# A change to a kernel

A Trainium2 kernel in raw Bass. Each change is traced through the code before it is run; then its result is given, and at the end why.

## The inputs

From the reference program:

~~~python
kernel_name = 'mk_adaln_attn_ffn_d1_seqx_r8_84e520'
~~~

The reference program's inputs, by name, type and shape:

~~~text
x: float32 [32, 32, 512]
itok_B_78_3631: int32 [32]
itok_Bx16_0_63: int32 [32, 16]
itok_B_207_1644: int32 [32]
L0_cond_log_dt: float32 [32]
L0_cond_C: float32 [32, 64, 2]
L0_cond_log_A_real: float32 [32, 64]
L0_cond_A_imag: float32 [32, 64]
L0_cond_D: float32 [32]
L0_attn_w_qkv: float32 [6144, 512]
L0_attn_w_dense: float32 [512, 4096]
L0_cond2_Wq: float32 [4096, 512]
L0_cond2_Wk: float32 [1024, 512]
L0_cond2_Wv: float32 [1024, 512]
L0_cond2_Wo: float32 [512, 4096]
L0_cond2_q_norm_w: float32 [128]
L0_cond2_k_norm_w: float32 [128]
L0_cond2_k_cache: float32 [64, 32, 8, 128]
L0_cond2_v_cache: float32 [64, 32, 8, 128]
L0_ffn_lora_A: float32 [8, 16, 512]
L0_ffn_lora_B: float32 [8, 512, 16]
L0_ffn_W: float32 [512, 512]
L0_ffn_bias: float32 [512]
L0_ffn_lora_weights: float32 [8]
~~~

## The kernel

This version passes the check below. Parts that the changes do not touch are left out, as marked.

~~~python
from contextlib import ExitStack
import numpy as np
import concourse.bass as bass
from concourse import mybir
F32 = mybir.dt.float32
F32R = mybir.dt.float32r
I32 = mybir.dt.int32
ALU = mybir.AluOpType
ACT = mybir.ActivationFunctionType
X = mybir.AxisListType.X
P = 128
B, S, E = 32, 32, 512
TOK = B * S
EC = E // P
TT = TOK // P
HALF = TOK // 2
HQ, HK, D = 32, 8, 128
# ... lines 18 to 43 left out
I_STEPS, J_STEPS = 16, 32
# ... lines 45 to 58 left out
C_COLS = C_RUNPOS + 1
# ... lines 60 to 81 left out
class Chain:
    def __init__(self, eng, sem):
        self.eng, self.sem, self.n = eng, sem, 0
    def __call__(self, instruction):
        self.n += 1
        instruction.then_inc(self.sem, 1)
        self.eng.wait_ge(self.sem, self.n)
# ... lines 89 to 109 left out
class Weights:
    def __init__(self, ctx, nc):
        self.raw = ctx.enter_context(nc.sbuf_tensor("w_raw", [P, 2, EC, 5 * D], F32))
        self.hi = ctx.enter_context(nc.sbuf_tensor("w_hi", [P, 2, EC, 5 * D], F32R))
        self.lo = ctx.enter_context(nc.sbuf_tensor("w_lo", [P, 2, EC, 5 * D], F32R))
HG = 8
GROUPS = S // HG
NA = ANG - 2
TOEP = 7
KERNELS_AFTER = {2: 5, 3: 11}
def ssm_conv(nc, io, cst, x_res, y_hi, y_lo, weights, space):
    with ExitStack() as ctx:
        sb = lambda name, shape, dt=F32: ctx.enter_context(nc.sbuf_tensor(name, shape, dt))
        ps = lambda name, shape: ctx.enter_context(nc.psum_tensor(name, shape, F32))
        sem = lambda name: ctx.enter_context(nc.semaphore(name))
# ... lines 125 to 131 left out
        ang = sb("ang", [P, S, NA])
# ... lines 133 to 189 left out
        def _(sp):
            sp.dma_start(modes[:, :, :].rearrange("p i h -> p (i h)"), io["modes"]).then_inc(modes_in, 16)
            sp.dma_start(cst[:, :], io["cst"]).then_inc(cst_in, 16)
# ... lines 193 to 198 left out
            sp.dma_start(x_res[:, :, :], io["xT"].rearrange("(c p) n -> p c n", p=P)).then_inc(x_in, 16)
# ... lines 200 to 242 left out
        def _(act):
# ... lines 244 to 250 left out
            nc.scalar.activation(step_ang[:, :, :], step_ang[:, :, :], ACT.Sin).then_inc(step_sines_ready, 1)
            def take_kernel(g):
                act.wait_ge(kern_done, g + 1)
                nc.scalar.activation(group(kern, g).rearrange("i h j -> i (h j)"), p_kern[:, g, 0:HG * J_STEPS],
                                     ACT.Copy).then_inc(kern_taken, 1)
            for g in range(GROUPS):
                act.wait_ge(angles_ready, g + 1)
                nc.scalar.activation(group(ang, g), group(ang, g), ACT.Sin).then_inc(sines_ready, 1)
                take_kernel(g)
            act.wait_ge(v_weights_in, 32)
            for q in range(S // 4):
                act.wait_ge(y_ready, q + 1)
                nc.scalar.activation(four_heads(y_hi[:, :, :], q), four_heads(y_flat, q), ACT.Copy).then_inc(hi_ready, 1)
                if q < EC:
                    for n, c in v_pieces(q):
                        nc.scalar.activation(weights.hi[:, n, c, 0:E], weights.raw[:, n, c, 0:E], ACT.Copy).then_inc(v_weights_hi, 1)
# ... lines 267 to 358 left out
        def _(pe):
            def kernels(g):
                pe.wait_ge(coef_ready, g + 1)
                for h in range(HG):
                    last = pe.matmul(p_kern[:, g, h * J_STEPS:(h + 1) * J_STEPS], coef[:, g * HG + h, :],
                                     ang[:, g * HG + h, 2 * I_STEPS:NA], start=True, stop=True)
                last.then_inc(kern_done, 1)
            def convolve(s):
# ... lines 367 to 369 left out
                for d in range(EC):
                    last = pe.matmul(p_conv[:, s // 4 % 2, s % 4, :, :], toep[:, s % TOEP, d * P:(d + 1) * P],
                                     u_rev[:, EC - 1 - d:2 * EC - 1 - d, s, :], start=(d == 0 and s % 4 == 0), stop=(d == EC - 1),
                                     skip_group_check=True)
                last.then_inc(conv_done, 1)
# ... lines 375 to 387 left out
def gqa(nc, io, cst, x_res, y_hi, y_lo, weights, tables):
    with ExitStack() as ctx:
        sb = lambda name, shape, dt=F32: ctx.enter_context(nc.sbuf_tensor(name, shape, dt))
        sem = lambda name: ctx.enter_context(nc.semaphore(name))
        w_raw, w_hi, w_lo = weights.raw[:, 0], weights.hi[:, 0], weights.lo[:, 0]
# ... lines 393 to 398 left out
        v_out = sb("v_out", [P, 2, E])
# ... lines 400 to 407 left out
        w_in = sem("w_in")
# ... lines 409 to 415 left out
        v_stored = [sem(f"v_stored{i}") for i in range(2)]
# ... lines 417 to 442 left out
        v_rows = io["v_attn"].rearrange("(t p) n -> p t n", p=P)
# ... lines 444 to 449 left out
        def _(sp):
            sp.dma_start(w_raw[:, :, 0:E], w_qkv[:, :, 0:E]).then_inc(w_in, 16)
            sp.dma_start(w_raw[:, :, E:5 * D], w_qkv[:, :, HQ * D:HQ * D + D]).then_inc(w_in, 16)
            sp.dma_start(wd_raw[:, :, :], w_dense[:, 0:G, :]).then_inc(wd_in, 16)
            for t in range(VT):
                sp.wait_ge(proj_taken, t + 1)
                sp.dma_start(v_rows[:, t % TT, t // TT * E:(t // TT + 1) * E], v_out[:, t % 2, :]).then_inc(v_stored[t % 2], 16)
            for i in range(2):
                sp.wait_ge(v_stored[i], 16 * VT // 2)
            def body(k, first, last):
                q_col, k_col, v_col = sp.snap(k * (G * D) + G * D), sp.snap(k * D + (HQ + 1) * D), sp.snap(k * D)
                d_row = sp.snap(k * G + G)
                if not first:
                    sp.wait_ge(val_done, 2 * k)
                sp.dma_start(v_nat[:, :, :], v_rows[:, :, bass.ds(v_col, D)]).then_inc(v_in, 16)
                if last:
                    sp.wait_ge(w_lo_ready, EC * HK)
                    sp.dma_start(weights.raw[:, 0, :, 0:E], w_next[:, :, 0:E]).then_inc(w_next_in, 16)
                    sp.wait_ge(wd_lo_ready, G * HK)
                    sp.dma_start(weights.raw[:, 1, :, 0:E], w_next[:, :, E:2 * E]).then_inc(w_next_in, 16)
                else:
                    sp.wait_ge(w_lo_ready, EC * (k + 1))
                    sp.dma_start(w_raw[:, :, 0:E], w_qkv[:, :, bass.ds(q_col, E)]).then_inc(w_in, 16)
                    sp.dma_start(w_raw[:, :, E:5 * D], w_qkv[:, :, bass.ds(k_col, D)]).then_inc(w_in, 16)
                    sp.wait_ge(wd_lo_ready, G * (k + 1))
                    sp.dma_start(wd_raw[:, :, :], w_dense[:, bass.ds(d_row, G), :]).then_inc(wd_in, 16)
# ... lines 476 to 479 left out
        def _(act):
            def split_w(k):
                act.wait_ge(w_in, 32 * k + 32)
                act.wait_ge(proj_done, TT if isinstance(k, int) and k == 0 else k * QT + VT)
                nc.scalar.activation(w_hi[:, :, :], w_raw[:, :, :], ACT.Copy).then_inc(w_hi_ready, 1)
            def split_next():
                act.wait_ge(w_next_in, 16)
                act.wait_ge(proj_done, VT + HK * QT)
                nc.scalar.activation(w_hi[:, :, 0:E], w_raw[:, :, 0:E], ACT.Copy).then_inc(w_hi_ready, 1)
            for t in range(VT):
# ... lines 490 to 492 left out
                if t >= 2:
                    act.wait_ge(v_stored[t % 2], 16 * (t // 2))
                nc.scalar.activation(v_out[:, t % 2, :], p_proj[:, t % 2, :], ACT.Copy).then_inc(proj_taken, 1)
# ... lines 496 to 498 left out
            def split_values(k, hf):
                act.wait_ge(val_done, 2 * k + hf + 1)
                for j in range(4):
                    nc.scalar.activation(pick(o_hi, hf, j), p_val[:, j, :, :].rearrange("p bg (g s) -> p bg g s", s=S),
                                         ACT.Copy).then_inc(o_hi_ready, 1)
            def split_wd(k):
# ... lines 505 to 509 left out
                for c in range(G):
                    nc.scalar.activation(wd_hi[:, c, :], wd_raw[:, c, :], ACT.Copy).then_inc(wd_hi_ready, 1)
            def body(k, first, last):
                for i in range(QT):
                    act.wait_ge(proj_done, k * QT + VT + i + 1)
                    hf, head = i // (G + 1), i % (G + 1)
                    if head < G:
                        to = q_t[:, hf * B // 2:(hf + 1) * B // 2, head, :]
                    else:
                        to = k_t[:, hf * HALF:(hf + 1) * HALF].rearrange("p (b s) -> p b s", s=S)
                    nc.scalar.activation(to, p_proj[:, i % 2, :].rearrange("p (b s) -> p b s", s=S), ACT.Copy).then_inc(proj_taken, 1)
# ... lines 521 to 541 left out
            for i in range(OT):
                act.wait_ge(out_added, (HK - 1) * OT + i + 3)
                at = slice(i // EC * HALF, (i // EC + 1) * HALF)
                nc.scalar.activation(y_hi[:, i % EC, at], x_res[:, i % EC, at], ACT.Copy).then_inc(x_hi_ready, 1)
        @block.vector
        def _(v):
# ... lines 548 to 582 left out
            def split_w(k, c):
# ... lines 584 to 586 left out
                v.tensor_tensor(w_lo[:, c, cols], w_raw[:, c, cols], w_hi[:, c, cols].bitcast(F32), ALU.subtract).then_inc(w_lo_ready, 1)
# ... lines 588 to 628 left out
            def split_x(i):
                v.wait_ge(x_hi_ready, i + 1)
                at = slice(i // EC * HALF, (i // EC + 1) * HALF)
                v.tensor_tensor(y_lo[:, i % EC, at], x_res[:, i % EC, at], y_hi[:, i % EC, at].bitcast(F32), ALU.subtract).then_inc(x_lo_ready, 1)
# ... lines 633 to 638 left out
        def _(pe):
# ... lines 640 to 648 left out
            def product_tile(k, i, between=lambda: None, final=False):
# ... lines 650 to 656 left out
                to = slice(i % EC * P, (i % EC + 1) * P)
# ... lines 658 to 673 left out
            def values(k, hf, first):
                if hf == 0:
                    pe.wait_ge(v_in, 16 * k + 16)
                pe.wait_ge(turned, 2 * k + hf + 1)
                if not (first and hf == 0):
                    pe.wait_ge(o_lo_ready, 8 * k + 4 * hf)
                for n in range(B // 2):
                    bg, j = n // 4, n % 4
                    rows = slice(S * j, S * j + S)
                    mm = pe.matmul(p_val[:, j, bg, :], v_nat[rows, hf * 4 + bg, :], probs_t[rows, hf, bg, :],
                                   start=True, stop=True)
                mm.then_inc(val_done, 1)
# ... lines 686 to 715 left out
def _loop(eng, start, end, body):
    with eng.Fori(start, end) as i:
        body(i)
QKV_CHUNKS = (HQ + 2 * HK) * D // E
LAG = 3
class PageTables:
    def __init__(self, ctx, nc):
        sb = lambda name, shape, dt=F32: ctx.enter_context(nc.sbuf_tensor(name, shape, dt))
# ... lines 724 to 730 left out
        self.keys_0 = sb("keys_0", [P, NPP + 1, HK, S])
        self.own_len = sb("own_len", [P, TT], I32)
        self.norm_w = sb("norm_w", [P, 2, D])
        sem = lambda name: ctx.enter_context(nc.semaphore(name))
        self.table_in = sem("table_in")
# ... lines 736 to 745 stand in the diff
                                                        skip_runtime_bounds_check_because="make_rows bounds the table on the chip")[1]
    def load_keys(self, sp, numbers, which, keys, done, k_pages):
        for j in which:
            sp.dma_start(keys[:, j, :, :].rearrange("p h s -> p (h s)"),
                         k_pages[bass.ds(numbers[j], 1), :, :].rearrange("o d n -> (o d) n")).then_inc(done, 16)
# ... lines 751 to 762 left out
    def make_rows(self, v, cst):
        v.wait_ge(self.table_in, 32)
        v.tensor_copy(self.len_f[:, :], self.len_i[:, :]).then_inc(self.len_ready, 1)
        v.tensor_scalar(self.pages[:, :], self.pages[:, :], 0, PAGES - 1, ALU.max, ALU.min).then_inc(self.pages_ready, 1)
        v.wait_ge(self.pages_ready, 1)
        v.tensor_copy(self.pages_f[:, :], self.pages[:, :]).then_inc(self.pages_ready, 1)
        v.wait_ge(self.pages_ready, 2)
        pages = self.pages_f[:, :].rearrange("p (b n) -> p b n", b=B)
        v.tensor_tensor(pages, pages, bc(cst[:, C_RUNPAGE:C_RUNPAGE + NPP], 1, [P, B, NPP]), ALU.mult).then_inc(self.pages_ready, 1)
        v.wait_ge(self.pages_ready, 3)
        v.tensor_reduce(self.rows_f[:, :, :], self.pages_f[:, :].rearrange("p (b g n) -> p b g n", b=B, g=GATHERS), X, ALU.add).then_inc(self.pages_ready, 1)
        v.wait_ge(self.pages_ready, 4)
        v.tensor_scalar(self.rows[:, :, :], self.rows_f[:, :, :], float(PSIZE // RUN), cst[:, C_RUNPOS:C_RUNPOS + 1],
                        ALU.mult, ALU.add).then_inc(self.rows_ready, 1)
def cached_qkv(nc, io, cst, x_res, x_hi, x_lo, weights, tables):
    with ExitStack() as ctx:
        sb = lambda name, shape, dt=F32: ctx.enter_context(nc.sbuf_tensor(name, shape, dt))
        sem = lambda name: ctx.enter_context(nc.semaphore(name))
        w_raw, w_hi, w_lo = (a[:, :, :, 0:E] for a in (weights.raw, weights.hi, weights.lo))
        len_i, norm_w = tables.own_len, tables.norm_w
        pos = sb("pos", [P, TT])
        quarter = sb("quarter", [P, 2])
        ang = sb("ang3", [P, 2, TT, D // 2])
        turns = sb("turns3", [P, 2, TT, D // 2])
        rot = sb("rot", [P, 2, 2, TT, D])
        squares = sb("squares", [P, 4, 4])
        rms = sb("rms", [P, 4, 4])
        eps = sb("eps", [P, 1])
        inv_rms = sb("inv_rms", [P, 4, 4])
        squared = sb("squared", [P, 4, D])
# ... lines 793 to 799 stand in the diff
        len_in = tables.own_in
        x_kept = sem("x_kept")
        w_in = [sem(f"w3_in{i}") for i in range(2)]
        step_s = sem("rot_step")
        angles3 = sem("angles3")
        sines3 = sem("sines3")
        hi_piece = sem("hi_piece")
# ... lines 807 to 813 stand in the diff
        rotated = sem("rotated")
        turned = sem("turned3")
        staged = sem("staged")
        stored = tables.qk_stored
        w_all = io["w_vkq_t"].rearrange("(c p) n -> p c n", p=P)
        v_rows = io["v_new"].rearrange("(t p) n -> p t n", p=P)
# ... lines 820 to 827 stand in the diff
            def load_w(n, slot, col):
# ... lines 829 to 880 stand in the diff
                elif u == 0:
                    act.wait_ge(x_kept, 16 * EC)
                nc.scalar.activation(stage[:, i % 4, :, :, :].rearrange("p b h s -> p h b s"),
# ... lines 884 to 944 stand in the diff
            step(v.memset(eps[:, :], EPS))
            step(v.memset(quarter[:, 0:1], 0.25))
            step(v.memset(quarter[:, 1:2], 0.0))
            for f in range(2):
                step(v.tensor_tensor(ang[:, f, :, :], bc(pos[:, :], 2, [P, TT, D // 2]),
                                     bc(cst[:, C_INVF:C_INVF + D // 2], 1, [P, TT, D // 2]), ALU.mult))
# ... lines 951 to 959 stand in the diff
                        w = bc(norm_w[:, which, at], 1, [P, TT, D // 2])
# ... lines 961 to 967 stand in the diff
                v.wait_ge(inv_ready, u + 1)
                if not (isinstance(u, int) and u < 4):
                    v.wait_ge(turned, u - 3)
                for h in range(4):
                    inv = inv_rms[:, i % 4, h:h + 1]
                    head = p_tile[:, i % 4, h * D:(h + 1) * D]
                    v.scalar_tensor_tensor(out=part_a[:, i % 4, h, :], in0=head, scalar=inv, in1=rot[:, key, 0, i % TT, :],
                                           op0=ALU.mult, op1=ALU.mult)
# ... lines 976 to 988 stand in the diff
                t = m * PAIR + i
                if i % TT == 0 and not (isinstance(t, int) and t == 0):
                    pe.wait_ge(lo_piece, (2 * m + i // TT) * EC)
                if not (isinstance(t, int) and t < 4):
                    pe.wait_ge(tile_taken, t - 3)
                rows = slice(i % TT * P, (i % TT + 1) * P)
                for c in range(EC):
                    mm = three_pass(pe, p_tile[:, i % 4, :], x_hi[:, c, rows], x_lo[:, c, rows],
# ... lines 997 to 1022 stand in the diff
        self.hi = ctx.enter_context(nc.sbuf_tensor("wo_hi", [P, 2, G, E], F32R))
        self.lo = ctx.enter_context(nc.sbuf_tensor("wo_lo", [P, 2, G, E], F32R))
        self.out_stored = [ctx.enter_context(nc.semaphore(f"out_stored{i}")) for i in range(2)]
        self.head_0 = ctx.enter_context(nc.sbuf_tensor("o_head_0", [P, B, G * S], F32))
        self.p_val = ctx.enter_context(nc.psum_tensor("p4_val", [P, 4, E], F32))
# ... lines 1028 to 1039 left out
    def take_values(self, nc, act, outs, slot, after):
        act.wait_ge(self.new_done, after + 1)
        nc.scalar.activation(outs[:, slot, :].rearrange("p (f h n) -> p f h n", f=2, h=4),
                             self.p_val[:, :, 0:2 * P].rearrange("p h (f n) -> p f h n", f=2), ACT.Copy).then_inc(self.out_ready, 1)
# ... lines 1044 to 1046 left out
def cached_attention(nc, io, cst, x_res, wo, tables):
    with ExitStack() as ctx:
        sb = lambda name, shape, dt=F32: ctx.enter_context(nc.sbuf_tensor(name, shape, dt))
        sem = lambda name: ctx.enter_context(nc.semaphore(name))
# ... lines 1051 to 1060 left out
        probs = sb("probs4", [P, 8, KEYS])
# ... lines 1062 to 1073 left out
        kq_in = (tables.kq_in_0, sem("kq_in1"))
# ... lines 1075 to 1119 left out
        def _(sp):
# ... lines 1121 to 1124 left out
            def body(m, first):
                for slot in range(2):
                    b = 2 * m + slot
                    done = kq_in[slot]
                    if first and slot == 1:
                        for i in range(4):
                            sp.wait_ge(tables.qk_stored[i], QK_STORES)
                    if not (first and slot == 0):
                        numbers = tables.page_numbers(nc, b)
                    if not first:
                        sp.wait_ge(k_lo_ready, (b - 1) * SPLITS)
                    if not (first and slot == 0):
                        tables.load_new(sp, b, queries[:, slot, :], keys[slot], done, qk)
                        tables.load_keys(sp, numbers, range(NPP), keys[slot], done, k_pages)
# ... lines 1139 to 1144 stand in the diff
            _loop(sp, 1, B // 2, lambda m: body(m, False))
            sp.dma_start(wo.raw[:, :, :, :], io["w_o_t"][0:2 * G * P, :].rearrange("(s g p) n -> p s g n", s=2, p=P)).then_inc(wo_in, 16)
            store(B // 2 - 1, 0)
        @block.gpsimd
        def _(pool):
            v_flat = v_pages.rearrange("o (t r) n -> (o t) (r n)", r=RUN)
            def gather(to, rows, source, done):
                pool.indirect_dma_start(to, None, source, bass.IndirectOffsetOnAxis(ap=rows, axis=0)).then_inc(done, 16)
# ... lines 1153 to 1156 left out
            def body(m, first):
                for slot in range(2):
                    b = 2 * m + slot
                    if not first:
                        pool.wait_ge(val_done, (b - 1) * HK)
                    if not (first and slot == 0):
                        row = pool.snap(b) if not first else b
                        if not first:
                            hold_wait(0)
                        nc.gpsimd.tensor_copy(rows_now[:, slot, :], rows[:, bass.ds(row, 1), :].rearrange("p o n -> p (o n)")).then_inc(rows_placed, 1)
                        pool.wait_ge(rows_placed, b + 1)
                        hold_wait(1)
                    for n in range(GATHERS):
                        gather(vals[:, slot, n, :], rows_now[:, slot, n:n + 1], v_flat, vals_gathered[slot])
# ... lines 1171 to 1178 left out
        def _(act):
            def split_hi(m, i):
                r = m * RB + i
                slot, k = i // HK, i % HK
                if k == 0:
                    return
                if k == 1:
                    act.wait_ge(kq_in[slot], LOADS * m + LOADS)
                if not (isinstance(r, int) and r < 2):
                    act.wait_ge(scores_done, r - 1)
                if k in QUERY_AT:
                    nc.scalar.activation(q_hi[:, slot, QUERY_AT[k]], queries[:, slot, QUERY_AT[k]], ACT.Copy).then_inc(q_hi_ready, 1)
                nc.scalar.activation(k_hi[:, i % 2, :].rearrange("p (n s) -> p n s", s=S), keys[slot][:, :, k, :], ACT.Copy).then_inc(k_hi_ready, 1)
# ... lines 1192 to 1196 left out
            def take_turned(m, i):
# ... lines 1198 to 1201 left out
                nc.scalar.activation(probs_t[:, i % 2, :, :], p_turn[:, :, :], ACT.Copy).then_inc(turned_taken, 1)
            def gather_new(m, i):
                if i % NEW == NEW - 1:
# ... lines 1205 to 1209 left out
                    nc.scalar.activation(probs_n[:, q % 2, :, :], probs[:, q % 2 * NEW:(q % 2 + 1) * NEW, CACHE:KEYS],
                                         ACT.Copy).then_inc(new_gathered, 1)
            def take_turned_new(m, q):
# ... lines 1213 to 1216 left out
                nc.scalar.activation(probs_nt[:, q % 2, :], p_val[:, 0, (2 + q % 2) * P:(3 + q % 2) * P], ACT.Copy).then_inc(new_taken, 1)
            def take_values(m, slot):
                if not (isinstance(m, int) and m == 0):
                    act.wait_ge(out_stored[slot], 32 * m)
                wo.take_values(nc, act, outs, slot, 2 * m + slot)
            def late(m, i):
# ... lines 1223 to 1228 left out
            def body(m, first):
                for i in range(RB):
                    split_hi(m, i)
                    step_of(m, i - 4, first, gather_new)
                    step_of(m, i - 5, first, late)
                    step_of(m, i - 2, first, exponent)
                    step_of(m, i - 6, first, later)
            body(0, True)
            _loop(act, 1, B // 2, lambda m: body(m, False))
            for i in range(RB, RB + 6):
# ... lines 1239 to 1246 left out
                if RB < i <= RB + G:
                    act.wait_ge(wo_in, 16)
                    nc.scalar.activation(wo.hi[:, 0, i - RB - 1, :], wo.raw[:, 0, i - RB - 1, :], ACT.Copy).then_inc(wo_hi_ready, 1)
        @block.vector
        def _(v):
            v.memset(pool_carrier[:, :], 1.0).then_inc(carrier_ready, 1)
            v.wait_ge(tables.len_ready, 1)
# ... lines 1254 to 1257 left out
            def split_lo(m, i):
                slot, k = i // HK, i % HK
                if k == 0:
                    return
                if k in QUERY_AT:
                    v.wait_ge(q_hi_ready, 4 * m + 2 * slot + (1 if k == 1 else 2))
                    v.tensor_tensor(q_lo[:, slot, QUERY_AT[k]], queries[:, slot, QUERY_AT[k]],
                                    q_hi[:, slot, QUERY_AT[k]].bitcast(F32), ALU.subtract).then_inc(q_lo_ready, 1)
                v.wait_ge(k_hi_ready, splits_to(m, i))
                v.tensor_tensor(k_lo[:, i % 2, :].rearrange("p (n s) -> p n s", s=S), keys[slot][:, :, k, :],
                                k_hi[:, i % 2, :].rearrange("p (n s) -> p n s", s=S).bitcast(F32), ALU.subtract).then_inc(k_lo_ready, 1)
# ... lines 1269 to 1286 left out
            def body(m, first):
                for i in range(RB):
                    step_of(m, i - 2, first, mask_scores)
                    split_lo(m, i)
                    step_of(m, i - 3, first, normalise)
                    if i % HK == 0:
                        make_mask(m, i // HK)
# ... lines 1294 to 1308 left out
        def _(pe):
# ... lines 1310 to 1344 left out
            def values(m, i):
# ... lines 1346 to 1366 left out
            def body(m, first):
                for i in range(RB):
                    scores(m, i)
                    step_of(m, i - 3, first, transposes)
                    step_of(m, i - 4, first, values)
# ... lines 1372 to 1376 left out
def output_ffn(nc, io, x_res, wo):
    with ExitStack() as ctx:
        sb = lambda name, shape, dt=F32: ctx.enter_context(nc.sbuf_tensor(name, shape, dt))
        sem = lambda name: ctx.enter_context(nc.semaphore(name))
# ... lines 1381 to 1384 left out
        w_raw, w_hi, w_lo = wo.raw, wo.hi, wo.lo
# ... lines 1386 to 1394 left out
        w_in = [sem(f"w5_in{i}") for i in range(2)]
# ... lines 1396 to 1414 left out
        PAIRS = HK // 2
# ... lines 1416 to 1424 left out
        def _(sp):
# ... lines 1426 to 1430 left out
            for to, name in ((lora_a[:, :], "lora_a"), (lora_b[:, :], "lora_b_t")):
                sp.dma_start(to, io[name]).then_inc(ffn_in, 16)
# ... lines 1433 to 1436 left out
            def body(m, first, last):
                for slot in range(2):
                    k = 2 * m + slot
                    oc, wr = sp.snap(k * P + 2 * P), sp.snap(k * G + 2 * G)
                    if not (first and slot == 0):
                        sp.wait_ge(w_lo_ready, k)
                    sp.dma_start(w_raw[:, slot, :, :], w_o[:, bass.ds(wr, G), :]).then_inc(w_in[slot], 16)
                    sp.wait_ge(o_lo_ready, 2 * k + 1)
                    sp.dma_start(o_raw[slot][:, :, :], o_all[:, :, bass.ds(oc, P)]).then_inc(o_in[slot], 16)
            body(0, True, False)
            sp.dma_start(x_res[:, :, :], io["x_mid"].rearrange("(c p) n -> p c n", p=P)).then_inc(x_back, 16)
            _loop(sp, 1, PAIRS - 1, lambda m: body(m, False, False))
            rows = io["out_t"].rearrange("(c p) n -> p c n", p=P)
            for i in range(OT):
                sp.wait_ge(final_ready, i + 1)
                sp.dma_start(rows[:, i % EC, tokens[i // EC]], x_res[:, i % EC, tokens[i // EC]]).then_inc(final_out, 16)
            sp.wait_ge(final_out, 16 * OT)
        @block.scalar
        def _(act):
            def body(m, first, last):
                for slot in range(2):
                    k = 2 * m + slot
                    start = first and slot == 0
                    if not first:
                        act.wait_ge(w_in[slot], 16 * m)
# ... lines 1462 to 1464 left out
                    if not start:
                        nc.scalar.activation(w_hi[:, slot, :, :], w_raw[:, slot, :, :], ACT.Copy).then_inc(w_hi_ready, 1)
                        act.wait_ge(o_in[slot], 16 * (m + slot))
                    for hf in range(2):
# ... lines 1469 to 1475 left out
                        nc.scalar.activation(o_hi[:, halves[hf], :], o_raw[slot][:, halves[hf], :], ACT.Copy).then_inc(o_hi_ready, 1)
# ... lines 1477 to 1481 left out
            nc.scalar.activation(w_hi[:, 0, :, :], w_ffn[:, :, :], ACT.Copy).then_inc(ffn_hi_ready, 1)
            for i in range(OT):
# ... lines 1484 to 1486 left out
                nc.scalar.activation(y_part(o_hi, i), y3[:, i % EC, tokens[i // EC]], ACT.Copy).then_inc(y_hi_ready, 1)
        @block.gpsimd
        def _(pool):
            def split_lo(m, slot):
                pool.wait_ge(w_hi_ready, 2 * m + slot)
                nc.gpsimd.tensor_tensor(w_lo[:, slot, :, :], w_raw[:, slot, :, :], w_hi[:, slot, :, :].bitcast(F32),
                                        ALU.subtract).then_inc(w_lo_ready, 1)
            def body(m):
                for slot in range(2):
                    split_lo(m, slot)
# ... lines 1497 to 1499 left out
        def _(v):
# ... lines 1501 to 1513 left out
            def body(m, first, last):
                for slot in range(2):
                    k = 2 * m + slot
                    for i in range(OT):
# ... lines 1518 to 1525 left out
                        if last and slot == 1:
                            if i < EC:
                                v.wait_ge(ffn_hi_ready, 1)
                                v.tensor_tensor(w_lo[:, 0, i, :], w_ffn[:, i, :], w_hi[:, 0, i, :].bitcast(F32), ALU.subtract).then_inc(ffn_lo_ready, 1)
# ... lines 1530 to 1551 left out
        def _(pe):
            def body(m, first, last):
                for slot in range(2):
# ... lines 1555 to 1557 left out
                    for i in range(OT):
# ... lines 1559 to 1562 left out
                        to = slice(i % EC * P, (i % EC + 1) * P)
# ... lines 1564 to 1581 left out
            for i in range(OT):
# ... lines 1583 to 1587 left out
                for c in range(EC):
                    to = slice(i % EC * P, (i % EC + 1) * P)
                    mm = three_pass(pe, p_out[:, i % 4, :], w_hi[:, 0, c, to], w_lo[:, 0, c, to],
                                    y_part(o_hi, i // EC * EC + c), y_part(o_lo, i // EC * EC + c), c == 0, c == EC - 1)
                mm.then_inc(ffn_done, 1)
def layouts(inputs):
    def lay(a):
        return np.ascontiguousarray(a)
    x = np.asarray(inputs["x"])
# ... lines 1597 to 1602 stand in the diff
        "length": lay(inputs["itok_B_78_3631"]),
        "modes": lay(np.concatenate([np.stack([np.broadcast_to(np.asarray(inputs["L0_cond_log_dt"])[None, :], (N_MODES, S)),
                                               np.asarray(inputs["L0_cond_log_A_real"]).T, np.asarray(inputs["L0_cond_A_imag"]).T,
                                               c[..., 0].T, c[..., 1].T], axis=1).reshape(N_MODES, 5 * S)] * 2)),
# ... lines 1607 to 1613 stand in the diff
        "k_norm": lay(inputs["L0_cond2_k_norm_w"]),
        "k_pages": lay(np.asarray(inputs["L0_cond2_k_cache"]).transpose(0, 3, 2, 1).reshape(PAGES, D, HK * PSIZE)),
        "v_pages": lay(np.asarray(inputs["L0_cond2_v_cache"]).reshape(PAGES, PSIZE, HK * D)),
        "w_o_t": lay(np.asarray(inputs["L0_cond2_Wo"]).T),
        "lora_a": lay(np.asarray(inputs["L0_ffn_lora_A"]).reshape(LORA_N * RANK, E)),
        "lora_b_t": lay(np.asarray(inputs["L0_ffn_lora_B"]).transpose(0, 2, 1).reshape(LORA_N * RANK, E)),
        "lora_w": lay(inputs["L0_ffn_lora_weights"]),
        "w_ffn_t": lay(np.asarray(inputs["L0_ffn_W"]).T),
        "bias": lay(inputs["L0_ffn_bias"]),
        "cst": constants(),
    }
def build(nc, io):
    io["kpad"] = nc.dram_tensor("kpad", (S * (P + E),), F32, kind="Internal").ap()
    io["v_attn"] = nc.dram_tensor("v_attn", (TOK, HK * D), F32, kind="Internal").ap()
    io["v_new"] = nc.dram_tensor("v_new", (TOK, HK * D), F32, kind="Internal").ap()
    io["qk_new"] = nc.dram_tensor("qk_new", (B, D, (HK + HQ) * S), F32, kind="Internal").ap()
    io["x_mid"] = nc.dram_tensor("x_mid", (E, TOK), F32, kind="Internal").ap()
    io["o_new"] = nc.dram_tensor("o_new", (B, D, HQ * S), F32, kind="Internal").ap()
    with ExitStack() as ctx:
        cst = ctx.enter_context(nc.sbuf_tensor("cst", [P, C_COLS], F32))
        x_res = ctx.enter_context(nc.sbuf_tensor("x_res", [P, EC, TOK], F32))
        tables = PageTables(ctx, nc)
        with ExitStack() as ctx2:
            y_hi = ctx2.enter_context(nc.sbuf_tensor("y_hi", [P, EC, TOK], F32R))
            y_lo = ctx2.enter_context(nc.sbuf_tensor("y_lo", [P, EC, TOK], F32R))
# ... lines 1639 to 1644 stand in the diff
        output_ffn(nc, io, x_res, wo)
def kernel(**inputs):
    import concourse.bacc as bacc
    from concourse.bass_utils import run_bass_kernel_spmd
    nc = bacc.Bacc("TRN2", target_bir_lowering=False, num_devices=1)
    arrays, io = {}, {}
    for name, a in layouts(inputs).items():
        arrays[f"in_{name}"] = a
        io[name] = nc.dram_tensor(f"in_{name}", a.shape, mybir.dt.from_np(a.dtype), kind="ExternalInput").ap()
    io["out_t"] = nc.dram_tensor("out_t", (E, TOK), F32, kind="ExternalOutput").ap()
    build(nc, io)
    r = run_bass_kernel_spmd(nc, [arrays], core_ids=[0])
    return np.ascontiguousarray(r.results[0]["out_t"].T).reshape(B, S, E)
~~~

## The check

Each version is built for the chip and then run in the instruction-level simulator with its race detector on. The run must end, and the outputs must be finite and agree with the reference within bounds. A version can fail by a data race, a semaphore race, a deadlock, NaN or inf, wrong values, a read of memory that it has not written, or a refusal by the build. The simulator fills memory that was never written with NaN and refuses most reads of bytes that still belong to an earlier tile.

## Change 1, to the kernel above

~~~diff
--- before.py
+++ after.py
@@ -736,10 +736,13 @@
         self.len_ready = sem("len_ready")
         self.own_in = sem("own_in")
         self.qk_stored = [sem(f"qk_stored{i}") for i in range(4)]
+        self.v_stored = [sem(f"v3_stored{i}") for i in range(2)]
         self.pages_ready = sem("pages_ready")
         self.rows_ready = sem("rows_ready")
         self.rows_placed = sem("rows_placed")
         self.kq_in_0 = sem("kq_in0")
+    def place_out(self, ctx, nc):
+        self.v_out = ctx.enter_context(nc.sbuf_tensor("v3_out", [P, 2, E], F32, side="right"))
     def page_numbers(self, nc, b):
         return nc.values_load_multi_w_load_instructions(self.pages[0:1, bass.ds(b * NPP, NPP)], engines=(mybir.EngineType.SP,),
                                                         min_val=0, max_val=PAGES - 1,
@@ -793,7 +796,7 @@
         part_a = sb("part_a", [P, 4, 4, D])
         part_b = sb("part_b", [P, 4, 4, D])
         stage = x_res[:, 2:4, :].rearrange("p c (i b h s) -> p (c i) b h s", i=2, b=4, h=4)
-        v_out = sb("v3_out", [P, 2, E])
+        v_out = tables.v_out
         p_tile = ctx.enter_context(nc.psum_tensor("p_tile", [P, 4, E], F32))
         p_turn = ctx.enter_context(nc.psum_tensor("p_turn", [P, 2, 4, P], F32))
         ident = cst[:, C_ID:C_ID + P]
@@ -807,7 +810,7 @@
         lo_piece = sem("lo_piece")
         tile_done = sem("tile_done")
         tile_taken = sem("tile_taken")
-        v_stored = [sem(f"v3_stored{i}") for i in range(2)]
+        v_stored = tables.v_stored
         squares_ready = sem("squares_ready")
         rms_ready = sem("rms_ready")
         inv_ready = sem("inv_ready")
@@ -820,8 +823,10 @@
         qk = io["qk_new"]
         PAIR = 2 * TT
         PAIRS = QKV_CHUNKS // 2
-        pairs = lambda body, eng: (body(1, True, False), _loop(eng, 2, PAIRS - 1, lambda m: body(m, False, False)),
-                                   body(PAIRS - 1, False, True))
+        TURNED = (QKV_CHUNKS - 2) * TT
+        pairs = lambda body, eng: (body(0, True, False), body(1, False, False),
+                                   _loop(eng, 2, PAIRS - 1, lambda m: body(m, False, False)), body(PAIRS - 1, False, True))
+        values = lambda i, first, last: first and i < TT or last and i >= TT
         block = ctx.enter_context(nc.Block())
         @block.sync
         def _(sp):
@@ -829,52 +834,52 @@
                 if not (isinstance(n, int) and n == 2):
                     sp.wait_ge(lo_piece, (n - 2) * EC)
                 sp.dma_start(w_raw[:, slot, :, :], w_all[:, :, bass.ds(col, E)]).then_inc(w_in[slot], 16)
-            for t in range(PAIR):
-                if t % TT == 4:
-                    load_w(t // TT + 2, t // TT, (t // TT + 2) * E)
-                sp.wait_ge(tile_taken, t + 1)
-                sp.dma_start(v_rows[:, t % TT, t // TT * E:(t // TT + 1) * E], v_out[:, t % 2, :]).then_inc(v_stored[t % 2], 16)
-                if t % 2 == 1 and t < TT:
-                    c = t // 2
-                    sp.dma_start(io["x_mid"].rearrange("(c p) n -> p c n", p=P)[:, c, :], x_res[:, c, :]).then_inc(x_kept, 16)
+            def store_values(w, i):
+                sp.wait_ge(tile_taken, w // TT * TURNED + w + 1)
+                sp.dma_start(v_rows[:, i % TT, w // TT * E:(w // TT + 1) * E], v_out[:, i % 2, :]).then_inc(v_stored[i % 2], 16)
             def body(m, first, last):
                 cols = [sp.snap((2 * m + 2 + i) * E) for i in range(2)]
-                to = [sp.snap((2 * m - 2 + i) * P) for i in range(2)]
-                for i in range(PAIR):
+                to = [sp.snap((2 * m - 1 + i) * P) if not (first and i == 0) else None for i in range(2)]
+                late = [TT - LAG + i // 2 if i % 2 == 0 else TT + i // 2 for i in range(2 * LAG)]
+                order = [*range(TT - LAG), *late, *range(TT + LAG, PAIR)] if last else range(PAIR)
+                for i in order:
                     if i % TT == EC + 1 and not last:
                         load_w(2 * m + 2 + i // TT, i // TT, cols[i // TT])
-                    sp.wait_ge(staged, (m - 1) * PAIR + i + 1)
+                    if values(i, first, last):
+                        store_values(i, i)
+                        if first and i % 2 == 1:
+                            c = i // 2
+                            sp.dma_start(io["x_mid"].rearrange("(c p) n -> p c n", p=P)[:, c, :], x_res[:, c, :]).then_inc(x_kept, 16)
+                        continue
+                    sp.wait_ge(staged, m * PAIR + i - TT + 1)
                     b0 = i % TT * 4
                     sp.dma_start(qk[b0:b0 + 4, :, bass.ds(to[i // TT], P)].rearrange("b d n -> d b n"),
                                  stage[:, i % 4, :, :, :].rearrange("d b h s -> d b (h s)")).then_inc(stored[i % 4], 16)
-                    if last and i == TT + 3:
+                    if last and i == 3:
                         sp.wait_ge(x_kept, 16 * EC)
-                        sp.wait_ge(stored[0], 16 * ((m - 1) * PAIR // 4 + TT // 4 + 1))
+                        sp.wait_ge(stored[0], 16 * ((m * PAIR - TT) // 4 + 1))
                         tables.load_new(sp, 0, x_res[:, 0, :], tables.keys_0, tables.kq_in_0, qk)
-            body(1, True, False)
+            body(0, True, False)
+            body(1, False, False)
             _loop(sp, 2, PAIRS - 1, lambda m: body(m, False, False))
             sp.wait_ge(tables.pages_ready, 1)
             tables.load_keys(sp, tables.page_numbers(nc, 0), range(NPP), tables.keys_0, tables.kq_in_0, io["k_pages"])
             body(PAIRS - 1, False, True)
-            for i in range(2):
-                sp.wait_ge(v_stored[i], 16 * PAIR // 2)
         @block.scalar
         def _(act):
-            for t in range(PAIR):
-                if t == TT:
-                    act.wait_ge(angles3, 1)
-                    nc.scalar.activation(ang[:, :, :, :], ang[:, :, :, :], ACT.Sin).then_inc(sines3, 1)
-                act.wait_ge(tile_done, t + 1)
-                if t >= 2:
-                    act.wait_ge(v_stored[t % 2], 16 * (t // 2))
-                nc.scalar.activation(v_out[:, t % 2, :], p_tile[:, t % 4, :], ACT.Copy).then_inc(tile_taken, 1)
+            def take_values(w, i):
+                if w == TT:
+                    act.wait_ge(tile_taken, TT + TURNED)
+                if w >= 2:
+                    act.wait_ge(v_stored[i % 2], 16 * (w // 2))
+                nc.scalar.activation(v_out[:, i % 2, :], p_tile[:, i % 4, :], ACT.Copy).then_inc(tile_taken, 1)
             def split_hi(n, slot, c):
                 if c == 0:
                     act.wait_ge(w_in[slot], 8 * (n - slot))
                     act.wait_ge(tile_done, (n - 1) * TT)
                 nc.scalar.activation(w_hi[:, slot, c, :], w_raw[:, slot, c, :], ACT.Copy).then_inc(hi_piece, 1)
             def put(m, i):
-                u = (m - 1) * PAIR + i
+                u = m * PAIR + i - TT
                 act.wait_ge(turned, u + 1)
                 if not (isinstance(u, int) and u < 4):
                     act.wait_ge(stored[i % 4], 4 * (u - i % 4))
@@ -884,61 +889,60 @@
                                      p_turn[:, i % 2, :, :].rearrange("p h (b s) -> p h b s", s=S), ACT.Copy).then_inc(staged, 1)
             def body(m, first, last):
                 for i in range(PAIR):
+                    if first and i == EC:
+                        act.wait_ge(angles3, 1)
+                        nc.scalar.activation(ang[:, :, :, :], ang[:, :, :, :], ACT.Sin).then_inc(sines3, 1)
                     act.wait_ge(tile_done, m * PAIR + i + 1)
+                    if values(i, first, last):
+                        if last and i - LAG < TT:
+                            put(m, i - LAG)
+                        take_values(i, i)
+                        continue
                     for h in range(4):
                         ins = nc.scalar.activation(squared[:, h, :], p_tile[:, i % 4, h * D:(h + 1) * D], ACT.Square,
                                                    accum_out=squares[:, i % 4, h:h + 1])
                     ins.then_inc(squares_ready, 1)
-                    act.wait_ge(squares_ready, (m - 1) * PAIR + i + 1)
+                    act.wait_ge(squares_ready, m * PAIR + i - TT + 1)
                     nc.scalar.activation(rms[:, i % 4, :], squares[:, i % 4, :], ACT.Sqrt, bias=eps[:, :], scale=1.0 / D).then_inc(rms_ready, 1)
-                    if i >= LAG:
+                    if i >= LAG + TT or not first and i >= LAG:
                         put(m, i - LAG)
                     elif not first:
                         put(m - 1, PAIR + i - LAG)
-                    if 1 <= i % TT <= EC and not (last and i >= TT):
+                    if 1 <= i % TT <= EC:
                         split_hi(2 * m + 1 + i // TT, (1 + i // TT) % 2, i % TT - 1)
             pairs(body, act)
-            for i in range(PAIR - LAG, PAIR):
-                put(PAIRS - 1, i)
         @block.gpsimd
         def _(pool):
             def split_lo(n, slot, c):
                 pool.wait_ge(hi_piece, (n - 1) * EC + c + 1)
                 nc.gpsimd.tensor_tensor(w_lo[:, slot, c, :], w_raw[:, slot, c, :], w_hi[:, slot, c, :].bitcast(F32),
                                         ALU.subtract).then_inc(lo_piece, 1)
-            for n in range(1, 3):
-                for c in range(EC):
-                    split_lo(n, n % 2, c)
+            for c in range(EC):
+                split_lo(1, 1, c)
             def rotate(m, i):
                 pool.wait_ge(tile_taken, m * PAIR + i + 1)
                 nc.gpsimd.tensor_tensor(part_a[:, i % 4, :, :], part_a[:, i % 4, :, :], part_b[:, i % 4, :, :],
                                         ALU.add).then_inc(rotated, 1)
             def tiles(m, first, last):
                 for i in range(PAIR):
-                    if i >= 1:
+                    if 1 <= i <= TT and not first or i > TT and not last:
                         rotate(m, i - 1)
-                    elif not first:
+                    elif i == 0 and not first:
                         rotate(m - 1, PAIR - 1)
-                    if 1 <= i % TT <= EC and not (last and i >= TT):
+                    if 1 <= i % TT <= EC and not values(i, first, last):
                         split_lo(2 * m + 1 + i // TT, (1 + i // TT) % 2, i % TT - 1)
-            tiles(1, True, False)
+            tiles(0, True, False)
+            tiles(1, False, False)
             _loop(pool, 2, PAIRS - 1, lambda m: tiles(m, False, False))
             pool.wait_ge(tables.rows_ready, 1)
             nc.gpsimd.tensor_copy(tables.rows_now[:, 0, :], tables.rows[:, 0, :]).then_inc(tables.rows_placed, 1)
             pool.wait_ge(tables.rows_placed, 1)
             tiles(PAIRS - 1, False, True)
-            rotate(PAIRS - 1, PAIR - 1)
         @block.vector
         def _(v):
             step = Chain(v, step_s)
-            def split_hi(n, slot, c):
-                if c == 0 and n == 2:
-                    v.wait_ge(w_in[slot], 16)
-                    v.wait_ge(tile_done, TT)
-                v.tensor_copy(w_hi[:, slot, c, :], w_raw[:, slot, c, :]).then_inc(hi_piece, 1)
             for c in range(EC):
-                split_hi(1, 1, c)
-            tables.make_rows(v, cst)
+                v.tensor_copy(w_hi[:, 1, c, :], w_raw[:, 1, c, :]).then_inc(hi_piece, 1)
             v.wait_ge(len_in, 16 * 6)
             step(v.tensor_copy(pos[:, :], len_i[:, :]))
             step(v.tensor_scalar(pos[:, :], pos[:, :], cst[:, C_SPOS:C_SPOS + 1], None, ALU.add))
@@ -951,9 +955,10 @@
             flat = lambda a: a[:, :, :, :].rearrange("p f t d -> p f (t d)")
             reduce_angle(step, v, flat(ang), flat(turns), bc(quarter[:, :], 2, [P, 2, TT * D // 2]))
             v.engine_nop().then_inc(angles3, 1)
+            tables.make_rows(v, cst)
             step(v.tensor_scalar(norm_w[:, 0, :], norm_w[:, 0, :], -SCALE, None, ALU.mult))
             v.wait_ge(sines3, 1)
-            for which in range(2):
+            for which in (1, 0):
                 for f in range(2):
                     for hf in range(2):
                         at = slice(hf * D // 2, (hf + 1) * D // 2)
@@ -961,7 +966,7 @@
                         step(v.tensor_tensor(rot[:, which, f, :, at], ang[:, f, :, :], w, ALU.mult))
                 step(v.tensor_scalar(rot[:, which, 1, :, D // 2:D], rot[:, which, 1, :, D // 2:D], -1.0, None, ALU.mult))
             def scale_and_rotate(m, i, key):
-                u = (m - 1) * PAIR + i
+                u = m * PAIR + i - TT
                 halves = lambda a: a.rearrange("p (f d) -> p f d", f=2)
                 v.wait_ge(rms_ready, u + 1)
                 v.reciprocal(inv_rms[:, i % 4, :], rms[:, i % 4, :]).then_inc(inv_ready, 1)
@@ -976,13 +981,11 @@
                     ins = v.scalar_tensor_tensor(out=halves(part_b[:, i % 4, h, :])[:, ::-1, :], in0=halves(head), scalar=inv,
                                                  in1=halves(rot[:, key, 1, i % TT, :]), op0=ALU.mult, op1=ALU.mult)
                 ins.then_inc(tile_taken, 1)
-            def tiles(m, key):
+            def tiles(m, first, last):
                 for i in range(PAIR):
-                    scale_and_rotate(m, i, key)
-            for c in range(EC):
-                split_hi(2, 0, c)
-            tiles(1, 1)
-            _loop(v, 2, PAIRS, lambda m: tiles(m, 0))
+                    if not values(i, first, last):
+                        scale_and_rotate(m, i, 1 if first or isinstance(m, int) and m == 1 and i < TT else 0)
+            pairs(tiles, v)
         @block.tensor
         def _(pe):
             def project(m, i):
@@ -997,26 +1000,21 @@
                                     w_hi[:, i // TT, c, :], w_lo[:, i // TT, c, :], c == 0, c == EC - 1)
                 mm.then_inc(tile_done, 1)
             def turn(m, i):
-                u = (m - 1) * PAIR + i
+                u = m * PAIR + i - TT
                 pe.wait_ge(rotated, u + 1)
                 if not (isinstance(u, int) and u < 2):
                     pe.wait_ge(staged, u - 1)
                 for h in range(4):
                     mm = pe.transpose(p_turn[:, i % 2, h, :], part_a[:, i % 4, h, :], ident)
                 mm.then_inc(turned, 1)
-            for i in range(PAIR):
-                project(0, i)
             def body(m, first, last):
                 for i in range(PAIR):
                     project(m, i)
-                    if i >= LAG:
+                    if i >= LAG and not values(i - LAG, first, last):
                         turn(m, i - LAG)
-                    elif not first:
+                    elif i < LAG and not first:
                         turn(m - 1, PAIR + i - LAG)
-            body(1, True, False)
-            _loop(pe, 2, PAIRS, lambda m: body(m, False, False))
-            for i in range(PAIR - LAG, PAIR):
-                turn(PAIRS - 1, i)
+            pairs(body, pe)
 class OutputWeights:
     def __init__(self, ctx, nc):
         self.raw = ctx.enter_context(nc.sbuf_tensor("wo_raw", [P, 2, G, E], F32))
@@ -1139,6 +1137,9 @@
                     row = sp.snap(b * S)
                     if not first:
                         store(m - 1, slot)
+                    if first and slot == 0:
+                        for i in range(2):
+                            sp.wait_ge(tables.v_stored[i], 16 * TT)
                     new = v_new[bass.ds(row, S), :].rearrange("t (q h d) -> h t q d", h=NEW, d=D)
                     sp.dma_start(vals_new[:, slot, :, :].rearrange("p q d -> p (q d)"), new).then_inc(v_new_in[slot], 16)
             body(0, True)
@@ -1597,6 +1598,7 @@
     u = x.transpose(2, 1, 0).reshape(EC, P, S * B)[:, ::-1]
     wqkv = np.asarray(inputs["L0_attn_w_qkv"]).T
     c = np.asarray(inputs["L0_cond_C"])
+    wv = np.asarray(inputs["L0_cond2_Wv"])
     return {
         "xT": lay(x.reshape(TOK, E).T),
         "u_rev": lay(u.reshape(E, S * B)),
@@ -1607,7 +1609,7 @@
         "D": lay(inputs["L0_cond_D"]),
         "w_qkv_t": lay(wqkv),
         "w_dense_t": lay(np.asarray(inputs["L0_attn_w_dense"]).T),
-        "w_vkq_t": lay(np.concatenate([inputs["L0_cond2_Wv"], inputs["L0_cond2_Wk"], inputs["L0_cond2_Wq"]]).T),
+        "w_vkq_t": lay(np.concatenate([wv[:E], inputs["L0_cond2_Wk"], inputs["L0_cond2_Wq"], wv[E:]]).T),
         "cache_len": lay(inputs["itok_B_207_1644"]),
         "block_table": lay(np.asarray(inputs["itok_Bx16_0_63"]).reshape(B * NPP)),
         "q_norm": lay(inputs["L0_cond2_q_norm_w"]),
@@ -1639,6 +1641,7 @@
             weights = Weights(ctx2, nc)
             ssm_conv(nc, io, cst, x_res, y_hi, y_lo, weights, tables.keys_0)
             gqa(nc, io, cst, x_res, y_hi, y_lo, weights, tables)
+            tables.place_out(ctx, nc)
             cached_qkv(nc, io, cst, x_res, y_hi, y_lo, weights, tables)
         wo = OutputWeights(ctx, nc)
         cached_attention(nc, io, cst, x_res, wo, tables)
~~~

### Trace

1. The hunks, in order.
- `PageTables`: new semaphores `v_stored`, and `place_out`, an SBUF tensor `v3_out` [P, 2, 512] F32 (4 KiB per partition) with `side="right"`.
- `cached_qkv` takes `v_out` and `v_stored` from `tables`.
- `pairs` starts at m=0; `TURNED` and `values` are new.
- SP: one body stores values and staged tiles, has a new order in the last pair, and loses the final `v_stored` wait.
- ACT: `take_values`, the `put` numbering, the Sin at i=4, no tail puts.
- Pool: chunk 2 moves into the body; rotate conditions.
- Vector: only chunk 1's hi copies remain; `make_rows` is later; `rot` order (1, 0); keys.
- PE: `turn` conditions; no prologue or tail.
- `cached_attention` SP: `v_stored` wait.
- `layouts`: `w_vkq_t` becomes v0, k0, k1, q0..q7, v1. `build` calls `place_out` after `gqa`.

2. Constants: TT=8, EC=4, PAIR=16, QKV_CHUNKS=48*128/512=12, PAIRS=6, TURNED=80. Tile t=16m+i has chunk 2m+i//8. Value tiles are t=0..7 and 88..95. `values` groups as (first and i<8) or (last and i>=8), which names exactly these. Turned tiles are t=8..87 with u=t-8, so u=0..79, and u%4 equals i%4 because 8 is a multiple of 4.

3. Weight chunks. Chunks 0 and 1 come from `gqa`, which loads `w_next[:, :, 0:E]` into raw slot 0 and `E:2 * E` into slot 1. SP loads at i=5 and 13 for m=0..4: n=2, slot 0; n=3, slot 1; up to 10 and 11, at column n*E. Vector copies chunk 1 into `w_hi` and Pool `split_lo(1, 1, c)` follows, giving `lo_piece`=4; `project(0, 8)` waits (0+1)*4=4. ACT skips i=1..4 of m=0 by `continue`; i=9..12 split n=2 into slot (1+1)%2=0 after `w_in[0]`>=8*2=16 and `tile_done`>=8. m=1 gives n=3, 4; m=5 gives n=11 with `w_in[1]`>=80, the fifth slot-1 load. At m=5, i=9..12 both ACT and Pool skip. Pool's n=2 waits `hi_piece`>=5..8. Vector's four increments precede ACT's because tile 8 needs `lo_piece`>=4. Loads wait `lo_piece`>=(n-2)*4, so raw is not replaced early; n=2 has no wait, and raw slot 0's last readers are in `gqa`.

4. Can `tile_taken` be met by the wrong engine's increments? ACT gives 1..8, Vector 9..88, ACT 89..96. Vector's tile 8 waits `rms_ready`>=1, which ACT issues after `take_values(7, 7)`; the PSUM page of the Trainium skill calls the ScalarE queue strict FIFO. At w=8, ACT executes `act.wait_ge(tile_taken, TT + TURNED)`, that is 88, before its next increment. SP's store waits w+1 for w<8 and 80+w+1=89..96 afterwards. PE's t-3: t=8 needs 5, t=12 needs 9, t=91 needs 88, t=92 needs 89. Each names the last reader of `p_tile[:, i % 4]`, so no bank is rewritten under a reader.

5. `put`, `turn`, `rotate`. First pair: ACT puts from i=11 (`put(0, 8)`, u=0, which waits `x_kept`>=64); PE turns from i=11; Pool rotates from i=9. m=1, i=0..2 supply (0, 13..15) on ACT and PE; Pool's i=0 supplies (0, 15). Middle pair m=3: `put(3, 0)` at i=3 has u=40, waits `turned`>=41 and `stored[0]`>=160, ten earlier slot-0 stores. Last pair: Pool rotates i-1=0..7, PE turns 5, 6, 7 at i=8, 9, 10, ACT puts the same there. Totals are 80 each.

6. Does the last pair lock up? SP order is 0..4, 5, 8, 6, 9, 7, 10, 11..15. ACT at i=8 does `put(5, 5)` (needs `turned`>=78, issued by PE after project(5, 8), which needs `tile_taken`>=85), then waits 88. Vector's tile 87 needs `rms_ready`>=80 from ACT i=7 and `turned`>=76, the turn PE issues at i=6, needing `staged`>=74 from ACT i=4. No link leads back to ACT i=8. ACT i=10 waits `v_stored[0]`>=80, which SP's store 8 raises; SP reaches it after staged tile 5 only. SP's 7 needs ACT's i=10, and ACT's i=11 needs store 9, already ahead of 7. No cycle.

7. First pair on SP: i=0..7 store values and, at odd i, x_res piece c=0..3 into `x_mid`. Load n=2 at i=5 depends on `tile_taken` 5 at most; n=3 at i=13 follows `staged`>=5, which is `put(0, 12)` at ACT i=15, before ACT's split of n=3 at m=1, i=1. Progress holds. `v_out` reuse: w=2 waits `v_stored[0]`>=16, w=8 waits 64 (stores 0, 2, 4, 6), w=9 waits 64 on the other slot. Each slot has its own semaphore, with one transfer in flight.

8. `qk` placement: `to` = (2m-1+half)*128, so k0 at 0 and q7 (m=5, half 0) at 9*128=1152, ending at 1280=(8+32)*32. The unused entries, None and 1280, are never indexed. `load_new` for batch 0 reads tiles with i%8==0, all in slot 0; the final one is u=72, and the wait is 16*((80-8)//4+1)=304, its 19th store. u=76 is not issued before i=4, so 304 cannot be reached by a later one.

9. Vector. Key 1 applies to m=0, i>=8 and m=1, i<8: k0 and k1. Register m gives key 0 and so does m=5. `rot` is complete for both before the first tile. `make_rows` has its own waits and feeds `pages_ready` and `rows_ready`, consumed before the last pair; nothing in it needs the angles and nothing ahead of it needs it. ACT's Sin waits `angles3` at m=0, i=4, and Vector needs nothing from ACT before that nop. `eps` is written through `step` before the same nop, so the first Sqrt at i=8 reads it initialised.

10. Removed end wait. Could `v_out` be reused, or `v_new` be read, while the last stores run? `v_out` belongs to the outer `ctx`, so later allocations do not take its bytes. The `v_new` read shown is `vals_new`, on SP; before slot 0 it waits `v_stored[i]`>=16*8=128, and 16 value tiles over two slots make 8 stores each. The DMA page of the Trainium skill makes the full count the proof of landing; 128 is the full count. SP's store of tile 95 waits `tile_taken`>=96, so PSUM readers are finished too.

11. Space: `cached_qkv` carries the same 4 KiB as before; `cached_attention` and `output_ffn` carry 4 KiB more. Their tensors and `C_COLS` are largely in left-out lines, so the total cannot be formed. The right-side placement keeps `v_out` off the left stack whose `ctx2` part is freed under it; that the builder takes `side` is not shown by any printed line.

12. Layout: rows of Wv split at 512; store columns 0:512 come from chunk 0 and 512:1024 from chunk 11, matching `w // TT * E`. No value is misplaced.

13. Nothing traced fails. The riskiest new access is the attention phase's read of `v_new` after the end wait was dropped, closed by `sp.wait_ge(tables.v_stored[i], 16 * TT)`. The remaining doubt is the 4 KiB kept alive through attention. The forecast is a pass.

Verdict before the run: it passes the check (chance of passing: 81 in 100).

### Result

The version passed the check. It also gave the right result on a Trainium2 chip.

## Why change 1 passed

A near version failed with a data race:

~~~text
RaceCondition: Single-core race (core 0)
WRITE(probs4) without proper synchronization with prior op READ(v3_out) that updates v3_stored0 to 128, but this WRITE only waited on v3_stored0 >= 112. The prior op is SDMA packets on HWDGE queue of SP (qSPDynamicHW) engines 0,1,2,3,4,5,6,7,8,9,10,11,12,13,14,15 (#229 on engine 0).
Prior Instruction I-3517 :  SP DMACopy wait:S[tile_taken]>=95 out=[dt.float32@v_new_set+786944:[[1024, 128], [1, 512]]] in=[dt.float32@v3_out_set:[[1024, 128], [1, 512]]] queue=qSPDynamicHW mode=Copy oob_is_err=True cce_op=AluOpType.bypass single_packet=False ant_dge_precooked=True  update:S[v3_stored0]+=16
[cut]
~~~

From that version to this one:

~~~diff
--- before.py
+++ after.py
@@ -742,4 +742,6 @@
         self.rows_placed = sem("rows_placed")
         self.kq_in_0 = sem("kq_in0")
+    def place_out(self, ctx, nc):
+        self.v_out = ctx.enter_context(nc.sbuf_tensor("v3_out", [P, 2, E], F32, side="right"))
     def page_numbers(self, nc, b):
         return nc.values_load_multi_w_load_instructions(self.pages[0:1, bass.ds(b * NPP, NPP)], engines=(mybir.EngineType.SP,),
@@ -795,5 +797,5 @@
         part_b = sb("part_b", [P, 4, 4, D])
         stage = x_res[:, 2:4, :].rearrange("p c (i b h s) -> p (c i) b h s", i=2, b=4, h=4)
-        v_out = sb("v3_out", [P, 2, E])
+        v_out = tables.v_out
         p_tile = ctx.enter_context(nc.psum_tensor("p_tile", [P, 4, E], F32))
         p_turn = ctx.enter_context(nc.psum_tensor("p_turn", [P, 2, 4, P], F32))
@@ -1640,4 +1642,5 @@
             ssm_conv(nc, io, cst, x_res, y_hi, y_lo, weights, tables.keys_0)
             gqa(nc, io, cst, x_res, y_hi, y_lo, weights, tables)
+            tables.place_out(ctx, nc)
             cached_qkv(nc, io, cst, x_res, y_hi, y_lo, weights, tables)
         wo = OutputWeights(ctx, nc)
~~~

The change removes the end wait `sp.wait_ge(v_stored[i], 16 * PAIR // 2)`, so the last value stores may still be reading `v3_out` and writing `v_new` when attention begins. Two lines cover this. The `v_new` read waits for `16 * TT` = 128 on each `v_stored` before the first `vals_new` load, and 16 value tiles over two slots give 8 stores, 128, each.

The source bytes are where the near version broke. `place_out` enters `v3_out` in the outer `ctx`, with `side="right"`, so leaving `cached_qkv` does not free it.

The near version allocated it with `sb("v3_out", [P, 2, E])` inside `cached_qkv`. Its bytes were free afterwards and `probs4` took them. The message names the pair: a write of `probs4` that waited only for 112, against I-3517's read of `v3_out`, which brings `v3_stored0` to 128. The output offset 786944 = 6*128*1024 + 512 is value tile w=14, slot 0. The 112 is likely ACT's own `16 * (w // 2)` at w=14; the instruction that writes `probs4` is not printed.

The rule comes from the DMA skill page and the message: only the full count shows that a transfer is done. The passing kernel had `v_out` inside `cached_qkv` too, and the removed end wait protected it there. This version also gave the right result on the chip.

The trace in hindsight. The forecast was right. Step 10 decided it: it asks whether `v_out` could be reused and closes that with the outer `ctx`, which is what the near version lacked. Step 13 names the `v_new` read as the riskiest access; the near version failed on the reuse of `v3_out`'s bytes, which step 10 had closed. Step 11 rested on left-out lines: the space total and the builder's acceptance of `side="right"`. The pass settles both, since the version built and ran. The counts recounted hold, among them 304 for the 19th slot-0 store, 80 turned tiles, 128 per `v_stored`, and SP's last-pair order with 8 after 5.

To carry over. When a change drops the wait for a phase's last DMA stores, check the stores' source buffer as well as their destination: a later wait on the full count protects the engine that waits and what is ordered after that wait, so in this kernel the buffer must outlive the phase or the writer of `probs4`, which took its bytes, needs that order.
